# A change to a kernel

A Trainium2 kernel in raw Bass for eight cores. Each change is traced through the code before it is run; then its result is given, and at the end why.

## The inputs

From the reference program:

~~~python
kernel_name = 'mk_seq_postln_d1_jaxref_2048_932df3'
def setup_inputs(seed: int = 0):
    np.random.seed(seed)
    _w = jnp.asarray
    def _L0_attn_setup():
        import jax, jax.numpy as jnp
        import numpy as np
        B, S, D = (2, 2048, 2048)
        H, KVH, DH = (16, 4, 128)
        WIN = 128
        THETA = 10000.0
        def _rotate_half(t):
            half = t.shape[-1] // 2
            return jnp.concatenate([-t[..., half:], t[..., :half]], axis=-1)
        def _rope_tables(seq_len, head_dim, theta, dtype):
            inv_freq = 1.0 / theta ** (jnp.arange(0, head_dim, 2, dtype=jnp.float32) / head_dim)
            freqs = jnp.arange(seq_len, dtype=jnp.float32)[:, None] * inv_freq[None, :]
            cos = jnp.repeat(jnp.cos(freqs), 2, axis=-1).astype(dtype)
            sin = jnp.repeat(jnp.sin(freqs), 2, axis=-1).astype(dtype)
            return (cos[None, :, None, :], sin[None, :, None, :])
        key = jax.random.key(seed)
        ks = jax.random.split(key, 5)
        return {'x': jax.random.normal(ks[0], (B, S, D), dtype=jnp.float32), 'Wq': jax.random.normal(ks[1], (H * DH, D), dtype=jnp.float32) * 0.02, 'Wk': jax.random.normal(ks[2], (KVH * DH, D), dtype=jnp.float32) * 0.02, 'Wv': jax.random.normal(ks[3], (KVH * DH, D), dtype=jnp.float32) * 0.02, 'Wo': jax.random.normal(ks[4], (D, H * DH), dtype=jnp.float32) * 0.02}
    _L0_attn_in = _L0_attn_setup()
    def _L0_ffn_setup():
        import jax, jax.numpy as jnp
        import numpy as np
        _FP4_LUT = jnp.array([0.0, 0.5, 1.0, 1.5, 2.0, 3.0, 4.0, 6.0, -0.0, -0.5, -1.0, -1.5, -2.0, -3.0, -4.0, -6.0], dtype=jnp.float32)
        GROUP_SIZE = 128
        EPS = 1e-06
        def _dequant_fp4(packed_i32, scales_f16, group_size):
            out_f, in_p = packed_i32.shape
            w = packed_i32.astype(jnp.uint32)
            shifts = jnp.arange(8, dtype=jnp.uint32) * 4
            nib = w[:, :, None] >> shifts & jnp.uint32(15)
            vals = _FP4_LUT[nib.astype(jnp.int32)].reshape(out_f, in_p * 8)
            s = scales_f16.astype(jnp.float32).T
            s_full = jnp.repeat(s, group_size, axis=1)
            return vals * s_full
        key = jax.random.key(seed)
        k1, k2, k3, k4, k5 = jax.random.split(key, 5)
        B, S, H, I = (4, 2048, 2048, 5632)
        x = jax.random.normal(k1, (B, S, H), dtype=jnp.float32)
        gate_up_packed = jax.random.randint(k2, (2 * I, H // 8), 0, 2147483647, dtype=jnp.int32)
        gate_up_scales = jax.random.uniform(k3, (H // GROUP_SIZE, 2 * I), dtype=jnp.float32).astype(jnp.float16)
        down_packed = jax.random.randint(k4, (H, I // 8), 0, 2147483647, dtype=jnp.int32)
        down_scales = jax.random.uniform(k5, (I // GROUP_SIZE, H), dtype=jnp.float32).astype(jnp.float16)
        return {'x': x, 'gate_up_packed': gate_up_packed, 'gate_up_scales': gate_up_scales, 'down_packed': down_packed, 'down_scales': down_scales}
    _L0_ffn_in = _L0_ffn_setup()
    _d = {
        "L0_attn_x": _L0_attn_in["x"],
        "L0_attn_Wq": _L0_attn_in["Wq"],
        "L0_attn_Wk": _L0_attn_in["Wk"],
        "L0_attn_Wv": _L0_attn_in["Wv"],
        "L0_attn_Wo": _L0_attn_in["Wo"],
        "L0_ffn_gate_up_packed": _L0_ffn_in["gate_up_packed"],
        "L0_ffn_gate_up_scales": _L0_ffn_in["gate_up_scales"],
        "L0_ffn_down_packed": _L0_ffn_in["down_packed"],
        "L0_ffn_down_scales": _L0_ffn_in["down_scales"],
    }
    _x0 = _d["L0_attn_x"]
    _d["L0_attn_x"] = jax.random.normal(jax.random.fold_in(jax.random.key(seed), 1), (4, 4096, 2048), dtype=_x0.dtype)
    del _x0
    return _d
~~~

## The kernel

This version passes the check below. Parts that the changes do not touch are left out, as marked.

~~~python
import numpy as np
import ml_dtypes
import concourse.bass as bass
import concourse.mybir as mybir
from concourse.bass_utils import run_bass_kernel_spmd
F32 = mybir.dt.float32
BF16 = mybir.dt.bfloat16
F16 = mybir.dt.float16
U16 = mybir.dt.uint16
AF = mybir.ActivationFunctionType
ALU = mybir.AluOpType
AX = mybir.AxisListType
BF = ml_dtypes.bfloat16
S = 4096
D = 2048
NH, KVH, DH = 16, 4, 128
II = 5632
NT = 16
SCALE = float(DH ** -0.5)
UP14 = float(2.0 ** 14)
NEG = -1e30
ORD = [13, 15, 14, 12, 11, 10, 9, 8, 7, 6, 5, 4, 3, 2, 1, 0]
NBLK = [min(2 * i + 3, 32) for i in range(NT)]
pi_d = np.array([4 * (p % 512) + p // 512 for p in range(D)])
pi_j = np.array([4 * (p % 1408) + p // 1408 for p in range(II)])
JOBS = []
for _kind, _sp in [("KV", 0), ("KV", 1), ("Q", 0), ("Q", 1)] + [
        (_k, _s) for _s in range(2, 8) for _k in ("KV", "Q")]:
# ... lines 29 to 35 left out
NJ = len(JOBS)
ROPE_RANK = []
# ... lines 38 to 41 left out
NROPE = _n
JOB_END = {}
for _n, _j in enumerate(JOBS):
    JOB_END[(_j[0], _j[1])] = _n + 1
ROPES_BY = {k: ROPE_RANK[e - 1] + 1 for k, e in JOB_END.items() if k[0] != "V"}
NU = 4 * NT
NROW = 4 * NU
U_BLK = [NBLK[ORD[u // 4]] for u in range(NU)]
U_CH = [(n + 7) // 8 for n in U_BLK]
U_PAIR = [(n + 1) // 2 for n in U_BLK]
CH0 = [0]
for _r in range(NROW):
    CH0.append(CH0[-1] + U_CH[_r // 4])
PAIR0 = [0]
for _u in range(NU):
    PAIR0.append(PAIR0[-1] + U_PAIR[_u])
NPAIR = PAIR0[-1]
PAIR_UNIT = [u for u in range(NU) for _ in range(U_PAIR[u])]
def on_dve(g):
    return g % 8 in (1, 4, 7)
DVE_EV, ACT_EV = [0], [0]
for _g in range(NPAIR):
    DVE_EV.append(DVE_EV[-1] + on_dve(_g))
    ACT_EV.append(ACT_EV[-1] + (not on_dve(_g)))
def pieces(n):
    if n <= 17:
        return [(0, 128 * n)]
    return [(0, 2048), (2048, 128 * n)]
PLAN = []
for _s in range(NROW + 9):
    q = [("Q", c) for c in range(U_CH[_s // 4])] if _s < NROW else []
    p = []
    if _s >= 5:
        u, quarter = divmod(_s - 5, 4)
        if u < NU:
            a = U_PAIR[u] * quarter // 4
            b = U_PAIR[u] * (quarter + 1) // 4
            p = [("T", PAIR0[u] + x) for x in range(a, b)]
    m = sorted([((i + 0.45) / len(q), e) for i, e in enumerate(q)]
               + [((i + 0.5) / len(p), e) for i, e in enumerate(p)], key=lambda z: z[0])
    row = []
    for _, e in m:
        row.append(e)
        if e[0] == "T" and e[1] >= 2:
            row.append(("A", e[1] - 2))
    if _s == NROW + 8:
        row += [("A", NPAIR - 2), ("A", NPAIR - 1)]
    PLAN.append(row)
NSEQ = 264
LAST = 259
def build_program():
    nc = bass.Bass("TRN2", target_bir_lowering=False)
    def inp(name, shape, dt):
        return nc.dram_tensor(name, shape, dt, kind="ExternalInput").ap()
# ... lines 96 to 99 left out
    wo_in = inp("wo_in", [NH, 128, D], F32)
    tab_in = inp("tab_in", [8, 128, 2, 512], F32)
    masks_in = inp("masks_in", [NT, 128, 2, 128], BF16)
# ... lines 103 to 106 left out
    out_t = nc.dram_tensor("out_t", [NT, 128, D], F32, kind="ExternalOutput").ap()
    qd = nc.dram_tensor("qd", [8, 128, NH, 2, 128], BF16, kind="Internal").ap()
    rd = nc.dram_tensor("rd", [NU, 128, 4], F32, kind="Internal").ap()
    ond = nc.dram_tensor("ond", [NT, 128, NH, 128], BF16, kind="Internal").ap()
    x2d = nc.dram_tensor("x2d", [NT, 128, D], F32, kind="Internal").ap()
    x2Td = nc.dram_tensor("x2Td", [8, 128, 16, 128], BF16, kind="Internal").ap()
    yd = nc.dram_tensor("yd", [8, 128, D], F32, kind="Internal").ap()
    def sb(name, kb, shape, dt):
        return nc.alloc_sbuf_tensor_at(name, shape, dt, offset=16512 + int(kb * 1024))
    Ks = [sb(f"K{s}", 4 * s, [128, 4, 512], BF16) for s in range(8)]
# ... lines 117 to 126 left out
    Pbig = [sb(f"Pbig{b}", 96 + 8 * b, [128, 4096], BF16) for b in range(8)]
    Ssml = [sb(f"Ssml{b}", 64 + 8.5 * b, [128, 2176], F32) for b in range(2)]
    Psml = [sb(f"Psml{b}", 81 + 4.25 * b, [128, 2176], BF16) for b in range(8)]
    Qt = [sb(f"Qt{b}", 160 + 4 * b, [128, NH, 128], BF16) for b in range(2)]
    mask = [sb(f"mask{b}", 168 + 4 * b, [128, 2, 128], BF16) for b in range(2)]
    PTs = [sb(f"PTs{b}", 176 + 2 * b, [128, 2, 512], BF16) for b in range(4)]
    Ost = [sb(f"Ost{b}", 184 + 4 * b, [128, NH, 128], BF16) for b in range(2)]
    Rsb = [sb(f"Rsb{b}", 192 + 2 * b, [128, 128, 4], F32) for b in range(2)]
    WO_KB = [116 + 4 * x for x in range(11)] + [20, 24, 28] + [52, 56]
    wo = [sb(f"wo{h}", WO_KB[h], [128, D], BF16) for h in range(NH)]
    On = [sb(f"On{b}", kb, [128, NH, 128], BF16) for b, kb in enumerate((196, 200, 192))]
# ... lines 138 to 146 left out
    X = [sb(f"X{b}", 40 + 2 * b, [128, 1024], U16) for b in range(4)]
# ... lines 148 to 157 left out
    ident = sb("ident", 206, [128, 128], BF16)
    pswap = sb("pswap", 206.25, [128, 128], BF16)
    mm = sb("mm", 206.5, [128, 4, 4], F32)
    mneg = sb("mneg", 206.5625, [128, 4], F32)
    lp = sb("lp", 206.625, [128, 2, 4, 2], F32)
    lsum = sb("lsum", 206.6875, [128, 2, 4], F32)
    rr = sb("rr", 206.75, [128, 2, 4], F32)
# ... lines 165 to 183 left out
    sem = nc.alloc_semaphore
# ... lines 185 to 190 left out
    dQs = [sem("dQsA"), sem("dQsB")]
    tJ, tSw, aA, vC, vR = sem("tJ"), sem("tSw"), sem("aA"), sem("vC"), sem("vR")
    dQt = [sem("dQtA"), sem("dQtB")]
    dMk = [sem("dMkA"), sem("dMkB")]
    dRw = [sem("dRwA"), sem("dRwB")]
    dRr = [sem("dRrA"), sem("dRrB")]
    dOs = [sem("dOsA"), sem("dOsB")]
    tQK, tT, tAV = sem("tQK"), sem("tT"), sem("tAV")
    vS, vM, vL, vRc, vEv, vO = (sem("vS"), sem("vM"), sem("vL"), sem("vRc"), sem("vEv"),
                                sem("vO"))
    aE, aEv = sem("aE"), sem("aEv")
    dWo = [sem(f"dWo{h}") for h in range(NH)]
# ... lines 203 to 225 left out
    aYr, aZr, aZb, aN = sem("aYr"), sem("aZr"), sem("aZb"), sem("aN")
    def bf(ap):
        return ap.bitcast(BF16)
    def own_blocks(ap):
        return ap.rearrange("p (t o q) -> p t o q", t=2, o=2)[:, :, 1, :]
    def S_row(s):
        return (Sbig if s < 128 else Ssml)[s % 2]
    def P_row(s):
        return (Pbig if s < 128 else Psml)[s % 8]
    EPI = {140 + 9 * j: j for j in range(8)}
    def y_count(p, dg, tt):
        if p == 1 and dg == 3:
            return 28 + tt + 1
        return 4 * (4 * p + dg) + tt // 2 + 1
    with (
        nc.psum_tensor("ps", [128, 4096], F32) as ps,
        nc.Block() as blk,
    ):
        def bank(b):
            return ps[:, 512 * b:512 * b + 512]
        def sbuf2(k):
            return ps[:, 1024 * (k % 2):1024 * (k % 2) + 1024]
        def pt(g):
            return bf(bank(4 + g % 2))
        @blk.tensor
        def _(te):
            te.wait_ge(dCon, 32)
            def swap(j):
                q = ROPE_RANK[j]
                te.wait_ge(aA, j + 1)
                if q >= 2:
                    te.wait_ge(vR, q - 1)
                te.matmul(bank(4 + q % 2), pswap[:], qtmp[q % 2][:],
                          start=True, stop=True).then_inc(tSw, 1)
            for j, (kind, sp, x) in enumerate(JOBS):
# ... lines 261 to 283 left out
                else:
                    for hh in range(2):
                        for c in range(16):
                            ins = te.matmul(out[:, 256 * hh:256 * hh + 256],
                                            wq[:, 2 * x + hh, c, :],
                                            own_blocks(xs[sp % 2][:, c, :]),
                                            start=(c == 0), stop=(c == 15))
                ins.then_inc(tJ, 1)
                if j >= 1 and JOBS[j - 1][0] != "V":
                    swap(j - 1)
            swap(NJ - 1)
            te.wait_ge(aA, NJ)
            te.wait_ge(vR, NROPE)
            for s in range(NROW + 9):
                for kind, e in PLAN[s]:
                    if kind == "Q":
# ... lines 300 to 302 left out
                        if hh == 0 and g == 0 and e == 0:
                            te.wait_ge(dQt[k % 2], 16 * (k // 2 + 1))
                            te.wait_ge(dMk[k % 2], 16 * (k // 2 + 1))
                        if n >= 2:
                            te.wait_ge(vS, n - 1)
                        b1 = min(8 * e + 8, U_BLK[u])
                        for b0 in range(8 * e, b1, 4):
# ... lines 310 to 317 left out
                            for b in masked:
                                c1 = 128 * (b - 8 * e)
                                ins = te.matmul(
                                    sbuf2(n)[:, c1:c1 + 128], ident[:],
                                    mask[k % 2][:, int(b > 0), :],
                                    start=False, stop=(b == masked[-1]))
                        ins.then_inc(tQK, 1)
                    elif kind == "T":
                        u = PAIR_UNIT[e]
                        if e == PAIR0[u]:
                            te.wait_ge(aE, 4 * u + 4)
                        if e >= 2:
                            if on_dve(e - 2):
                                te.wait_ge(vEv, DVE_EV[e - 1])
                            else:
                                te.wait_ge(aEv, ACT_EV[e - 1])
                        b0 = 2 * (e - PAIR0[u])
                        for b in range(b0, min(b0 + 2, U_BLK[u])):
                            for hh in range(4):
                                ins = te.transpose(
                                    pt(e)[:, 512 * (b - b0) + 128 * hh:
                                          512 * (b - b0) + 128 * hh + 128],
                                    P_row(4 * u + hh)[:, 128 * b:128 * b + 128], ident[:])
                        ins.then_inc(tT, 1)
                    else:
                        u = PAIR_UNIT[e]
                        if on_dve(e):
                            te.wait_ge(vEv, DVE_EV[e + 1])
                        else:
                            te.wait_ge(aEv, ACT_EV[e + 1])
                        if e == PAIR0[u] and u >= 2:
                            te.wait_ge(vO, u - 1)
                        b0 = 2 * (e - PAIR0[u])
                        for b in range(b0, min(b0 + 2, U_BLK[u])):
                            ins = te.matmul(bank(6 + u % 2),
                                            Vs[b // 4][:, b % 4, 128 * (u % 4):
                                                       128 * (u % 4) + 128],
                                            PTs[e % 4][:, b - b0, :],
                                            start=(b == 0), stop=(b == U_BLK[u] - 1))
                        ins.then_inc(tAV, 1)
            def x2_transposes(k):
                te.wait_ge(aXb, k + 1)
                for c in range(16):
                    dst = bf(bank(4 * (k % 2) + 2 + c // 8))
                    ins = te.transpose(dst[:, 128 * (c % 8):128 * (c % 8) + 128],
                                       x2b[k % 2][:, 128 * c:128 * c + 128], ident[:])
                    if c % 8 == 7:
                        ins.then_inc(tXT, 1)
# ... lines 366 to 441 left out
        def _(sc):
            for j, (kind, sp, x) in enumerate(JOBS):
                q = ROPE_RANK[j]
                sc.wait_ge(tJ, j + 1)
                if kind == "V":
                    sc.activation(Vs[sp][:, x, :], bank(j % 4), AF.Copy).then_inc(aA, 1)
                else:
                    if q >= 2:
                        sc.wait_ge(tSw, q - 1)
                    sc.activation(qtmp[q % 2][:], bank(j % 4), AF.Copy).then_inc(aA, 1)
            def exp_piece(s, x):
                u, hh = divmod(s, 4)
                a, b = pieces(U_BLK[u])[x]
                last = x == len(pieces(U_BLK[u])) - 1
                if x == 0:
                    sc.wait_ge(vM, s + 1)
                    if s == 128:
                        sc.wait_ge(aE, 128)
                    if hh == 0 and u >= 2:
                        sc.wait_ge(tT, PAIR0[u - 1])
                        sc.wait_ge(vRc, u - 1)
                ins = sc.activation(P_row(s)[:, a:b], S_row(s)[:, a:b], AF.Exp,
                                    bias=mneg[:, s % 4:s % 4 + 1], scale=-1.0,
                                    accum_out=lp[:, u % 2, hh, x:x + 1])
                if last:
                    ins.then_inc(aE, 1)
            for s in range(NROW + 9):
                todo = list(range(len(pieces(U_BLK[(s - 1) // 4])))) if 1 <= s <= NROW else []
                if todo:
                    exp_piece(s - 1, todo.pop(0))
                seen = 0
                for kind, e in PLAN[s]:
                    if kind != "T" or on_dve(e):
                        continue
                    if seen == 1 and todo:
                        exp_piece(s - 1, todo.pop(0))
                    seen += 1
                    sc.wait_ge(tT, e + 1)
                    if e >= 4:
                        sc.wait_ge(tAV, e - 3)
                    w = 512 * min(2, U_BLK[PAIR_UNIT[e]] - 2 * (e - PAIR0[PAIR_UNIT[e]]))
                    sc.activation(PTs[e % 4][:].rearrange("p a b -> p (a b)")[:, :w],
                                  pt(e)[:, :w], AF.Copy).then_inc(aEv, 1)
                if todo:
                    exp_piece(s - 1, todo.pop(0))
            def x2_cast(k):
                sc.wait_ge(vX2, k + 1)
                if k >= 2:
                    sc.wait_ge(tXT, 2 * (k - 1))
                sc.activation(x2b[k % 2][:], r1[k % 2][:], AF.Copy).then_inc(aXb, 1)
            def x2T_evac(k):
                if k >= 10:
                    sc.wait_ge(dX2s[k % 2], 16 * ((k - 8) // 2))
                for half in range(2):
                    sc.wait_ge(tXT, 2 * k + half + 1)
                    if k < 8:
                        dst = x2T[:, 8 * half:8 * half + 8, 128 * k:128 * k + 128]
                    else:
                        dst = x2s[k % 2][:, 8 * half:8 * half + 8, :]
                    src = bf(bank(4 * (k % 2) + 2 + half))
                    sc.activation(dst, src.rearrange("p (c q) -> p c q", q=128),
                                  AF.Copy).then_inc(aXT, 1)
            def x2_rstd(k):
                sc.wait_ge(vVi, k + 1)
                sc.activation(rstd[:, k % 2:k % 2 + 1], vi[:, k % 2:k % 2 + 1],
                              AF.Sqrt).then_inc(aRs, 1)
# ... lines 508 to 511 left out
            def y_squares(tt, dg):
                sc.wait_ge(vY if tt % 2 and dg < 3 else aY, y_count(1, dg, tt))
                q = 8 * dg + tt
                if q >= 1:
                    sc.wait_ge(aYq, q)
                sc.activation(junk[:], yres[tt][:, 512 * dg:512 * dg + 512], AF.Square,
                              accum_out=yq[:, tt, dg:dg + 1]).then_inc(aYq, 1)
            def y_rstd(j):
                if j is None:
                    sc.wait_ge(vYi, 1)
                    sc.activation(yr[:], yi[:], AF.Sqrt).then_inc(aYr, 1)
                else:
                    sc.wait_ge(vYi, j + 2)
                    sc.activation(yr[:, j:j + 1], yi[:, j:j + 1], AF.Sqrt).then_inc(aYr, 1)
            def normalise(p, j):
                gj = 8 * p + j
                dst = yep[j % 2] if p == 0 else yres[j]
                sc.wait_ge(vZi, gj + 1)
                sc.activation(zr[:, j % 2:j % 2 + 1], zi[:, j % 2:j % 2 + 1],
                              AF.Sqrt).then_inc(aZr, 1)
                sc.wait_ge(aZr, gj + 1)
                sc.activation(zbi[:, j % 2:j % 2 + 1], zn[:, j % 2:j % 2 + 1], AF.Copy,
                              scale=zr[:, j % 2:j % 2 + 1]).then_inc(aZb, 1)
                sc.wait_ge(aZb, gj + 1)
                sc.activation(dst[:], dst[:], AF.Identity, bias=zbi[:, j % 2:j % 2 + 1],
                              scale=zr[:, j % 2:j % 2 + 1]).then_inc(aN, 1)
# ... lines 538 to 580 left out
        def _(v):
            for j, (kind, sp, x) in enumerate(JOBS):
# ... lines 583 to 608 left out
                v.tensor_tensor(dst, src, tmp, ALU.add).then_inc(vR, 1)
            v.wait_ge(tJ, NJ)
            def o_evac(u):
                k, g = divmod(u, 4)
                v.wait_ge(tAV, PAIR0[u + 1])
                v.wait_ge(dRr[u % 2], 16 * (u // 2 + 1))
                if g == 0 and k >= 2:
                    v.wait_ge(dOs[k % 2], 16 * (k // 2))
                v.tensor_tensor(Ost[k % 2][:, 4 * g:4 * g + 4, :],
                                bank(6 + u % 2).rearrange("p (h q) -> p h q", h=4),
                                Rsb[u % 2][:].rearrange("p q h -> p h q"),
                                ALU.mult).then_inc(vO, 1)
            def l_recip(u):
                if u >= 2:
                    v.wait_ge(dRw[u % 2], 16 * (u // 2))
                v.wait_ge(vL, u + 1)
                v.reciprocal(rr[:, u % 2, :], lsum[:, u % 2, :]).then_inc(vRc, 1)
            for s in range(NROW + 9):
                u, hh = divmod(s, 4)
                need_l = s >= 5 and (s - 5) % 4 == 0 and (s - 5) // 4 < NU
                if need_l:
                    ul = (s - 5) // 4
                    np_ = len(pieces(U_BLK[ul]))
                    v.wait_ge(aE, 4 * ul + 4)
                    v.tensor_reduce(lsum[:, ul % 2, :], lp[:, ul % 2, :, :np_], AX.X,
                                    ALU.add).then_inc(vL, 1)
                for kind, e in PLAN[s]:
                    if kind == "Q":
                        n = CH0[s] + e
                        wid = 128 * (min(8 * e + 8, U_BLK[u]) - 8 * e)
                        if e == 0 and s >= 2:
                            v.wait_ge(aE, s - 1)
                        v.wait_ge(tQK, n + 1)
                        v.tensor_scalar(S_row(s)[:, 1024 * e:1024 * e + wid],
                                        sbuf2(n)[:, :wid], -SCALE, None, ALU.mult, ALU.min,
                                        accum_out=mm[:, s % 4, e:e + 1]).then_inc(vS, 1)
                    elif kind == "T" and on_dve(e):
                        v.wait_ge(tT, e + 1)
                        if e >= 4:
                            v.wait_ge(tAV, e - 3)
                        w = 512 * min(2, U_BLK[PAIR_UNIT[e]] - 2 * (e - PAIR0[PAIR_UNIT[e]]))
                        v.tensor_copy(PTs[e % 4][:].rearrange("p a b -> p (a b)")[:, :w],
                                      pt(e)[:, :w]).then_inc(vEv, 1)
# ... lines 652 to 658 left out
                if s < NROW:
                    v.wait_ge(vS, CH0[s + 1])
                    v.tensor_reduce(mneg[:, s % 4:s % 4 + 1], mm[:, s % 4, :U_CH[u]], AX.X,
                                    ALU.min).then_inc(vM, 1)
# ... lines 663 to 716 left out
            def y_stats(dg):
                for tt in range(8):
                    v.wait_ge(vY if tt % 2 else aY, y_count(0, dg, tt))
                    v.bn_stats(yb[:, tt, dg, :], yst[tt][:]).then_inc(vYb, 1)
# ... lines 721 to 733 left out
            def y_scale_last(j):
                v.wait_ge(aYq, 25 + j)
                v.tensor_reduce(ya[:, j:j + 1], yq[:, j, :], AX.X, ALU.add).then_inc(vYa, 1)
                v.wait_ge(vYa, j + 1)
                v.tensor_scalar(ye[:, j:j + 1], ya[:, j:j + 1], 1.0 / D, 1e-6, ALU.mult,
                                ALU.add).then_inc(vYe, 1)
                v.wait_ge(vYe, j + 2)
                v.reciprocal(yi[:, j:j + 1], ye[:, j:j + 1]).then_inc(vYi, 1)
# ... lines 742 to 754 left out
            def z_stats(p, j):
                gj = 8 * p + j
                z = yep[j % 2] if p == 0 else yres[j]
                v.wait_ge(vZ, gj + 1)
                for dg in range(4):
                    ins = v.bn_stats(zb[:, j % 2, dg, :], z[:, 512 * dg:512 * dg + 512])
                ins.then_inc(vZb, 1)
# ... lines 762 to 831 left out
        def _(gp):
            for c in range(4):
                gp.dma_start(out=xs[0][:, 4 * c:4 * c + 4, :], in_=x_in[0, c]
                             ).then_inc(dX0[c], 16)
                gp.dma_start(out=wk[:, 4 * c:4 * c + 4, :], in_=wk_in[c]
                             ).then_inc(dWk[c], 16)
            gp.dma_start(out=wv[:], in_=wv_in[:, :, :]).then_inc(dWv, 16)
            gp.dma_start(out=xs[1][:].rearrange("p (a c) q -> p a c q", a=4),
                         in_=x_in[1].rearrange("a p c q -> p a c q")).then_inc(dX[1], 16)
            for c in range(4):
                gp.dma_start(out=wq[:, 4 * c:4 * c + 4, :, :], in_=wq_in[c]
                             ).then_inc(dWq[c], 16)
            for sp in range(2, 8):
                gp.wait_ge(tJ, JOB_END[("Q", sp - 2)])
                gp.dma_start(out=xs[sp % 2][:].rearrange("p (a c) q -> p a c q", a=4),
                             in_=x_in[sp].rearrange("a p c q -> p a c q")
                             ).then_inc(dX[sp % 2], 16)
            gp.wait_ge(tQK, CH0[128])
            gp.wait_ge(tT, PAIR0[32])
            gp.wait_ge(tAV, PAIR0[32])
            for h in range(NH):
                gp.dma_start(out=wo[h][:], in_=wo_in[h]).then_inc(dWo[h], 16)
        @blk.sync
        def _(sy):
            sy.dma_start(out=ident[:], in_=ident_in[:, :]).then_inc(dCon, 16)
            sy.dma_start(out=pswap[:], in_=pswap_in[:, :]).then_inc(dCon, 16)
            for sp in range(2):
                sy.dma_start(out=tab[sp][:], in_=tab_in[sp]).then_inc(dTab[sp], 16)
            def load_q(k):
                i = ORD[k]
                for b in range(2):
                    sy.wait_ge(dQs[b], 16 * (4 * (i // 2 + 1)))
                if k >= 2:
                    sy.wait_ge(tQK, CH0[16 * (k - 1)])
                sy.dma_start(out=Qt[k % 2][:], in_=qd[i // 2][:, :, i % 2, :]
                             ).then_inc(dQt[k % 2], 16)
                sy.dma_start(out=mask[k % 2][:], in_=masks_in[i]).then_inc(dMk[k % 2], 16)
            for j, (kind, sp, x) in enumerate(JOBS):
                if kind == "Q":
                    n = 8 * sp + x
                    sy.wait_ge(vR, ROPE_RANK[j] + 1)
                    sy.dma_start(out=qd[sp][:, 2 * x:2 * x + 2, :, :], in_=Qst[n % 2][:]
                                 ).then_inc(dQs[n % 2], 16)
                    if x == 7 and sp + 2 < 8:
                        sy.dma_start(out=tab[sp % 2][:], in_=tab_in[sp + 2]
                                     ).then_inc(dTab[sp % 2], 16)
                if kind == "Q" and sp == 7 and x == 0:
                    sy.wait_ge(tJ, JOB_END[("Q", 6)])
                    load_q(0)
            load_q(1)
            for u in range(NU):
                k, g = divmod(u, 4)
                sy.wait_ge(vRc, u + 1)
                sy.dma_start(out=rd[u], in_=rr[:, u % 2, :]).then_inc(dRw[u % 2], 16)
                sy.wait_ge(dRw[u % 2], 16 * (u // 2 + 1))
                if u >= 2:
                    sy.wait_ge(vO, u - 1)
                else:
                    sy.wait_ge(vR, NROPE)
                sy.dma_start(out=Rsb[u % 2][:],
                             in_=rd[u].unsqueeze(0).broadcast_to([128, 128, 4])
                             ).then_inc(dRr[u % 2], 16)
                if g == 3 and k + 2 < NT:
                    load_q(k + 2)
                if g == 1 and k >= 1:
                    sy.wait_ge(vO, 4 * k)
                    sy.dma_start(out=ond[k - 1], in_=Ost[(k - 1) % 2][:]
                                 ).then_inc(dOs[(k - 1) % 2], 16)
            def load_on(k):
                sy.wait_ge(dOs[k % 2], 16 * (k // 2 + 1))
                if k >= 3:
                    sy.wait_ge(tWo, 2 * (k - 2))
                sy.dma_start(out=On[k % 3][:], in_=ond[k]).then_inc(dOr[k % 3], 16)
            def load_xres(k):
                if k >= 2:
                    sy.wait_ge(vW, 4 * (k - 1))
                sy.dma_start(out=xres[k % 2][:], in_=xres_in[ORD[k]]
                             ).then_inc(dXr[k % 2], 16)
            def load_unit(t):
                if t >= 4:
                    sy.wait_ge(vDec, t - 3)
                sy.dma_start(out=X[t % 4][:], in_=units_in[t % 132]).then_inc(dU[t % 4], 16)
            load_on(0)
            load_on(1)
            sy.wait_ge(tQK, CH0[NROW])
            load_xres(0)
            load_xres(1)
            sy.wait_ge(vO, NU)
            sy.dma_start(out=ond[15], in_=Ost[1][:]).then_inc(dOs[1], 16)
            load_on(2)
# ... lines 922 to 937 left out
            def load_ep(j):
                if j >= 1:
                    sy.wait_ge(vZ, j)
                else:
                    for tt in range(8):
                        sy.wait_ge(dY[tt], 64)
                if j >= 2:
                    sy.wait_ge(dOut[j % 2], 16 * (j // 2))
                sy.dma_start(out=yep[j % 2][:], in_=yd[j]).then_inc(dYe[j % 2], 16)
                sy.dma_start(out=x2e[:], in_=x2d[j]).then_inc(dXe, 16)
# ... lines 948 to 989 left out
def _rope_tables():
    inv_freq = 1.0 / (10000.0 ** (np.arange(0, DH, 2, dtype=np.float32) / DH))
    freqs = np.arange(S, dtype=np.float32)[:, None] * inv_freq[None, :]
    cos = np.repeat(np.cos(freqs), 2, axis=-1).astype(np.float32).T.copy()
    sin = np.repeat(np.sin(freqs), 2, axis=-1).astype(np.float32).T.copy()
    sin_eff = sin.copy()
    sin_eff[:64] *= -1.0
    return cos, sin_eff
def _positions(par):
    return list(range(32)) if par else [31] + list(range(31))
def _masks(par):
    out = np.zeros((NT, 128, 2, 128), np.float32)
    tri = np.where(np.arange(128)[None, :] <= np.arange(128)[:, None], 0.0, NEG)
    pos = _positions(par)
    for i in range(NT):
        t = 2 * i + par
        for p in range(NBLK[i]):
            if pos[p] <= t:
                continue
            assert p in (0, NBLK[i] - 1)
            out[i, :, int(p > 0), :] = tri if pos[p] == t + 1 else NEG
    return out.astype(BF)
# ... lines 1012 to 1018 left out
    wo = np.asarray(L0_attn_Wo, dtype=np.float32)
# ... lines 1020 to 1081 left out
~~~

## The check

Each version is built for the chip and then run in the instruction-level simulator with its race detector on. The run must end, and the outputs must be finite and agree with the reference within bounds. A version can fail by a data race, a semaphore race, a deadlock, NaN or inf, wrong values, a read of memory that it has not written, or a refusal by the build. The simulator fills memory that was never written with NaN and refuses most reads of bytes that still belong to an earlier tile. The race detector takes semaphore waits and drains, with what follows from them, as order. Queue order serves between TensorE's matmuls and transposes, except in the row-tile case below; on another engine it does not order a compute instruction's write after an earlier compute instruction's read, whatever the distance. It also counts as data races, when nothing orders them, two engines on one PSUM bank and 32-partition quadrant, reads included; two matmuls from different row tiles of one tiling mode into one bank and quadrant; and two Pool instructions in which different Q7 cores both read or both write the same 16 partitions, the cores being counted from each operand's start partition. A wait on an engine's compute instruction covers its earlier compute instructions. Most reads of SBUF or PSUM bytes last written under another tensor's name are refused, padding included.

## Change 1, to the kernel above

~~~diff
--- before.py
+++ after.py
@@ -57,36 +57,19 @@
     PAIR0.append(PAIR0[-1] + U_PAIR[_u])
 NPAIR = PAIR0[-1]
 PAIR_UNIT = [u for u in range(NU) for _ in range(U_PAIR[u])]
-def on_dve(g):
-    return g % 8 in (1, 4, 7)
-DVE_EV, ACT_EV = [0], [0]
-for _g in range(NPAIR):
-    DVE_EV.append(DVE_EV[-1] + on_dve(_g))
-    ACT_EV.append(ACT_EV[-1] + (not on_dve(_g)))
-def pieces(n):
-    if n <= 17:
-        return [(0, 128 * n)]
-    return [(0, 2048), (2048, 128 * n)]
 PLAN = []
-for _s in range(NROW + 9):
+for _s in range(NROW + 10):
     q = [("Q", c) for c in range(U_CH[_s // 4])] if _s < NROW else []
     p = []
-    if _s >= 5:
-        u, quarter = divmod(_s - 5, 4)
-        if u < NU:
-            a = U_PAIR[u] * quarter // 4
-            b = U_PAIR[u] * (quarter + 1) // 4
-            p = [("T", PAIR0[u] + x) for x in range(a, b)]
+    if _s >= 7:
+        u, third = divmod(_s - 7, 4)
+        if u < NU and third < 3:
+            a = U_PAIR[u] * third // 3
+            b = U_PAIR[u] * (third + 1) // 3
+            p = [("A", PAIR0[u] + x) for x in range(a, b)]
     m = sorted([((i + 0.45) / len(q), e) for i, e in enumerate(q)]
                + [((i + 0.5) / len(p), e) for i, e in enumerate(p)], key=lambda z: z[0])
-    row = []
-    for _, e in m:
-        row.append(e)
-        if e[0] == "T" and e[1] >= 2:
-            row.append(("A", e[1] - 2))
-    if _s == NROW + 8:
-        row += [("A", NPAIR - 2), ("A", NPAIR - 1)]
-    PLAN.append(row)
+    PLAN.append([e for _, e in m])
 NSEQ = 264
 LAST = 259
 def build_program():
@@ -106,7 +89,7 @@
     units_in = inp("units_in", [132, 128, 1024], U16)
     out_t = nc.dram_tensor("out_t", [NT, 128, D], F32, kind="ExternalOutput").ap()
     qd = nc.dram_tensor("qd", [8, 128, NH, 2, 128], BF16, kind="Internal").ap()
-    rd = nc.dram_tensor("rd", [NU, 128, 4], F32, kind="Internal").ap()
+    rd = nc.dram_tensor("rd", [NU, 4, 128], F32, kind="Internal").ap()
     ond = nc.dram_tensor("ond", [NT, 128, NH, 128], BF16, kind="Internal").ap()
     x2d = nc.dram_tensor("x2d", [NT, 128, D], F32, kind="Internal").ap()
     x2Td = nc.dram_tensor("x2Td", [8, 128, 16, 128], BF16, kind="Internal").ap()
@@ -124,17 +107,18 @@
     qtmp = [sb(f"qtmp{b}", 202 + b, [128, 512], BF16) for b in range(2)]
     Qst = [sb(f"Qst{b}", 204 + b, [128, 2, 2, 128], BF16) for b in range(2)]
     Sbig = [sb(f"Sbig{b}", 64 + 16 * b, [128, 4096], F32) for b in range(2)]
-    Pbig = [sb(f"Pbig{b}", 96 + 8 * b, [128, 4096], BF16) for b in range(8)]
+    Pbig = [sb(f"Pbig{b}", 96 + 8 * b, [128, 4096], BF16) for b in range(3)]
+    Tbig = [sb(f"Tbig{b}", kb, [128, 4, 32, 128], BF16) for b, kb in enumerate((120, 169))]
     Ssml = [sb(f"Ssml{b}", 64 + 8.5 * b, [128, 2176], F32) for b in range(2)]
-    Psml = [sb(f"Psml{b}", 81 + 4.25 * b, [128, 2176], BF16) for b in range(8)]
+    Psml = [sb(f"Psml{b}", 81 + 4.25 * b, [128, 2176], BF16) for b in range(3)]
+    Tsml = [sb(f"Tsml{b}", kb, [128, 4, 17, 128], BF16) for b, kb in enumerate((94, 169))]
     Qt = [sb(f"Qt{b}", 160 + 4 * b, [128, NH, 128], BF16) for b in range(2)]
-    mask = [sb(f"mask{b}", 168 + 4 * b, [128, 2, 128], BF16) for b in range(2)]
-    PTs = [sb(f"PTs{b}", 176 + 2 * b, [128, 2, 512], BF16) for b in range(4)]
-    Ost = [sb(f"Ost{b}", 184 + 4 * b, [128, NH, 128], BF16) for b in range(2)]
-    Rsb = [sb(f"Rsb{b}", 192 + 2 * b, [128, 128, 4], F32) for b in range(2)]
-    WO_KB = [116 + 4 * x for x in range(11)] + [20, 24, 28] + [52, 56]
+    mask = [sb(f"mask{b}", 168 + 0.5 * b, [128, 2, 128], BF16) for b in range(2)]
+    Ost = [sb(f"Ost{b}", 152 + 4 * b, [128, NH, 128], BF16) for b in range(2)]
+    Rsb = [sb(f"Rsb{b}", 201 + 2 * b, [128, 4, 128], F32) for b in range(2)]
+    WO_KB = [112 + 4 * x for x in range(10)] + [20, 24, 28] + [52, 56, 60]
     wo = [sb(f"wo{h}", WO_KB[h], [128, D], BF16) for h in range(NH)]
-    On = [sb(f"On{b}", kb, [128, NH, 128], BF16) for b, kb in enumerate((196, 200, 192))]
+    On = [sb(f"On{b}", kb, [128, NH, 128], BF16) for b, kb in enumerate((196, 192, 200))]
     xres = [sb(f"xres{b}", 8 * b, [128, D], F32) for b in range(2)]
     r1 = [sb(f"r1{b}", 160 + 8 * b, [128, D], F32) for b in range(2)]
     x2b = [sb(f"x2b{b}", 176 + 4 * b, [128, D], BF16) for b in range(2)]
@@ -159,8 +143,7 @@
     pswap = sb("pswap", 206.25, [128, 128], BF16)
     mm = sb("mm", 206.5, [128, 4, 4], F32)
     mneg = sb("mneg", 206.5625, [128, 4], F32)
-    lp = sb("lp", 206.625, [128, 2, 4, 2], F32)
-    lsum = sb("lsum", 206.6875, [128, 2, 4], F32)
+    lp = sb("lp", 206.625, [128, 2, 4], F32)
     rr = sb("rr", 206.75, [128, 2, 4], F32)
     sb1 = sb("sb1", 206.8125, [128, 2, 4, 6], F32)
     mv = sb("mv", 207.0, [128, 2, 2], F32)
@@ -195,10 +178,10 @@
     dRw = [sem("dRwA"), sem("dRwB")]
     dRr = [sem("dRrA"), sem("dRrB")]
     dOs = [sem("dOsA"), sem("dOsB")]
-    tQK, tT, tAV = sem("tQK"), sem("tT"), sem("tAV")
-    vS, vM, vL, vRc, vEv, vO = (sem("vS"), sem("vM"), sem("vL"), sem("vRc"), sem("vEv"),
-                                sem("vO"))
-    aE, aEv = sem("aE"), sem("aEv")
+    dPT = [sem(f"dPT{h}") for h in range(4)]
+    tQK, tAV = sem("tQK"), sem("tAV")
+    vS, vM, vRc, vO = sem("vS"), sem("vM"), sem("vRc"), sem("vO")
+    aE = sem("aE")
     dWo = [sem(f"dWo{h}") for h in range(NH)]
     dOr = [sem(f"dOr{b}") for b in range(3)]
     dXr = [sem("dXrA"), sem("dXrB")]
@@ -231,7 +214,9 @@
     def S_row(s):
         return (Sbig if s < 128 else Ssml)[s % 2]
     def P_row(s):
-        return (Pbig if s < 128 else Psml)[s % 8]
+        return (Pbig if s < 128 else Psml)[s % 3]
+    def T_unit(u):
+        return (Tbig if u < 32 else Tsml)[u % 2]
     EPI = {140 + 9 * j: j for j in range(8)}
     def y_count(p, dg, tt):
         if p == 1 and dg == 3:
@@ -244,9 +229,7 @@
         def bank(b):
             return ps[:, 512 * b:512 * b + 512]
         def sbuf2(k):
-            return ps[:, 1024 * (k % 2):1024 * (k % 2) + 1024]
-        def pt(g):
-            return bf(bank(4 + g % 2))
+            return ps[:, 1024 * (k % 3):1024 * (k % 3) + 1024]
         @blk.tensor
         def _(te):
             te.wait_ge(dCon, 32)
@@ -294,7 +277,7 @@
             swap(NJ - 1)
             te.wait_ge(aA, NJ)
             te.wait_ge(vR, NROPE)
-            for s in range(NROW + 9):
+            for s in range(NROW + 10):
                 for kind, e in PLAN[s]:
                     if kind == "Q":
                         u, hh = divmod(s, 4)
@@ -303,8 +286,8 @@
                         if hh == 0 and g == 0 and e == 0:
                             te.wait_ge(dQt[k % 2], 16 * (k // 2 + 1))
                             te.wait_ge(dMk[k % 2], 16 * (k // 2 + 1))
-                        if n >= 2:
-                            te.wait_ge(vS, n - 1)
+                        if n >= 3:
+                            te.wait_ge(vS, n - 2)
                         b1 = min(8 * e + 8, U_BLK[u])
                         for b0 in range(8 * e, b1, 4):
                             w = 128 * (min(b0 + 4, b1) - b0)
@@ -322,37 +305,19 @@
                                     mask[k % 2][:, int(b > 0), :],
                                     start=False, stop=(b == masked[-1]))
                         ins.then_inc(tQK, 1)
-                    elif kind == "T":
+                    else:
                         u = PAIR_UNIT[e]
                         if e == PAIR0[u]:
-                            te.wait_ge(aE, 4 * u + 4)
-                        if e >= 2:
-                            if on_dve(e - 2):
-                                te.wait_ge(vEv, DVE_EV[e - 1])
-                            else:
-                                te.wait_ge(aEv, ACT_EV[e - 1])
-                        b0 = 2 * (e - PAIR0[u])
-                        for b in range(b0, min(b0 + 2, U_BLK[u])):
-                            for hh in range(4):
-                                ins = te.transpose(
-                                    pt(e)[:, 512 * (b - b0) + 128 * hh:
-                                          512 * (b - b0) + 128 * hh + 128],
-                                    P_row(4 * u + hh)[:, 128 * b:128 * b + 128], ident[:])
-                        ins.then_inc(tT, 1)
-                    else:
-                        u = PAIR_UNIT[e]
-                        if on_dve(e):
-                            te.wait_ge(vEv, DVE_EV[e + 1])
-                        else:
-                            te.wait_ge(aEv, ACT_EV[e + 1])
-                        if e == PAIR0[u] and u >= 2:
-                            te.wait_ge(vO, u - 1)
+                            for h in range(4):
+                                te.wait_ge(dPT[h], 16 * (u + 1))
+                            if u >= 2:
+                                te.wait_ge(vO, u - 1)
                         b0 = 2 * (e - PAIR0[u])
                         for b in range(b0, min(b0 + 2, U_BLK[u])):
                             ins = te.matmul(bank(6 + u % 2),
                                             Vs[b // 4][:, b % 4, 128 * (u % 4):
                                                        128 * (u % 4) + 128],
-                                            PTs[e % 4][:, b - b0, :],
+                                            T_unit(u)[:, :, b, :],
                                             start=(b == 0), stop=(b == U_BLK[u] - 1))
                         ins.then_inc(tAV, 1)
             def x2_transposes(k):
@@ -449,41 +414,21 @@
                     if q >= 2:
                         sc.wait_ge(tSw, q - 1)
                     sc.activation(qtmp[q % 2][:], bank(j % 4), AF.Copy).then_inc(aA, 1)
-            def exp_piece(s, x):
+            for s in range(NROW):
                 u, hh = divmod(s, 4)
-                a, b = pieces(U_BLK[u])[x]
-                last = x == len(pieces(U_BLK[u])) - 1
-                if x == 0:
-                    sc.wait_ge(vM, s + 1)
-                    if s == 128:
-                        sc.wait_ge(aE, 128)
-                    if hh == 0 and u >= 2:
-                        sc.wait_ge(tT, PAIR0[u - 1])
-                        sc.wait_ge(vRc, u - 1)
-                ins = sc.activation(P_row(s)[:, a:b], S_row(s)[:, a:b], AF.Exp,
-                                    bias=mneg[:, s % 4:s % 4 + 1], scale=-1.0,
-                                    accum_out=lp[:, u % 2, hh, x:x + 1])
-                if last:
-                    ins.then_inc(aE, 1)
-            for s in range(NROW + 9):
-                todo = list(range(len(pieces(U_BLK[(s - 1) // 4])))) if 1 <= s <= NROW else []
-                if todo:
-                    exp_piece(s - 1, todo.pop(0))
-                seen = 0
-                for kind, e in PLAN[s]:
-                    if kind != "T" or on_dve(e):
-                        continue
-                    if seen == 1 and todo:
-                        exp_piece(s - 1, todo.pop(0))
-                    seen += 1
-                    sc.wait_ge(tT, e + 1)
-                    if e >= 4:
-                        sc.wait_ge(tAV, e - 3)
-                    w = 512 * min(2, U_BLK[PAIR_UNIT[e]] - 2 * (e - PAIR0[PAIR_UNIT[e]]))
-                    sc.activation(PTs[e % 4][:].rearrange("p a b -> p (a b)")[:, :w],
-                                  pt(e)[:, :w], AF.Copy).then_inc(aEv, 1)
-                if todo:
-                    exp_piece(s - 1, todo.pop(0))
+                n = 128 * U_BLK[u]
+                sc.wait_ge(vM, s + 1)
+                if s >= 3:
+                    sc.wait_ge(dPT[(s - 3) % 4], 16 * ((s - 3) // 4 + 1))
+                if hh == 0 and u >= 2:
+                    sc.wait_ge(vRc, u - 1)
+                if s == 128:
+                    sc.wait_ge(aE, 128)
+                    for h in range(4):
+                        sc.wait_ge(dPT[h], 16 * 32)
+                sc.activation(P_row(s)[:, :n], S_row(s)[:, :n], AF.Exp,
+                              bias=mneg[:, s % 4:s % 4 + 1], scale=-1.0,
+                              accum_out=lp[:, u % 2, hh:hh + 1]).then_inc(aE, 1)
             def x2_cast(k):
                 sc.wait_ge(vX2, k + 1)
                 if k >= 2:
@@ -616,22 +561,18 @@
                     v.wait_ge(dOs[k % 2], 16 * (k // 2))
                 v.tensor_tensor(Ost[k % 2][:, 4 * g:4 * g + 4, :],
                                 bank(6 + u % 2).rearrange("p (h q) -> p h q", h=4),
-                                Rsb[u % 2][:].rearrange("p q h -> p h q"),
+                                Rsb[u % 2][:],
                                 ALU.mult).then_inc(vO, 1)
             def l_recip(u):
+                v.wait_ge(aE, 4 * u + 4)
                 if u >= 2:
                     v.wait_ge(dRw[u % 2], 16 * (u // 2))
-                v.wait_ge(vL, u + 1)
-                v.reciprocal(rr[:, u % 2, :], lsum[:, u % 2, :]).then_inc(vRc, 1)
-            for s in range(NROW + 9):
+                v.reciprocal(rr[:, u % 2, :], lp[:, u % 2, :]).then_inc(vRc, 1)
+            for s in range(NROW + 10):
                 u, hh = divmod(s, 4)
                 need_l = s >= 5 and (s - 5) % 4 == 0 and (s - 5) // 4 < NU
                 if need_l:
                     ul = (s - 5) // 4
-                    np_ = len(pieces(U_BLK[ul]))
-                    v.wait_ge(aE, 4 * ul + 4)
-                    v.tensor_reduce(lsum[:, ul % 2, :], lp[:, ul % 2, :, :np_], AX.X,
-                                    ALU.add).then_inc(vL, 1)
                 for kind, e in PLAN[s]:
                     if kind == "Q":
                         n = CH0[s] + e
@@ -642,13 +583,6 @@
                         v.tensor_scalar(S_row(s)[:, 1024 * e:1024 * e + wid],
                                         sbuf2(n)[:, :wid], -SCALE, None, ALU.mult, ALU.min,
                                         accum_out=mm[:, s % 4, e:e + 1]).then_inc(vS, 1)
-                    elif kind == "T" and on_dve(e):
-                        v.wait_ge(tT, e + 1)
-                        if e >= 4:
-                            v.wait_ge(tAV, e - 3)
-                        w = 512 * min(2, U_BLK[PAIR_UNIT[e]] - 2 * (e - PAIR0[PAIR_UNIT[e]]))
-                        v.tensor_copy(PTs[e % 4][:].rearrange("p a b -> p (a b)")[:, :w],
-                                      pt(e)[:, :w]).then_inc(vEv, 1)
                     elif kind == "A" and e + 1 == PAIR0[PAIR_UNIT[e] + 1]:
                         o_evac(PAIR_UNIT[e])
                     if need_l:
@@ -846,11 +780,39 @@
                 gp.dma_start(out=xs[sp % 2][:].rearrange("p (a c) q -> p a c q", a=4),
                              in_=x_in[sp].rearrange("a p c q -> p a c q")
                              ).then_inc(dX[sp % 2], 16)
-            gp.wait_ge(tQK, CH0[128])
-            gp.wait_ge(tT, PAIR0[32])
-            gp.wait_ge(tAV, PAIR0[32])
-            for h in range(NH):
-                gp.dma_start(out=wo[h][:], in_=wo_in[h]).then_inc(dWo[h], 16)
+            for u in range(NU):
+                k, g = divmod(u, 4)
+                gp.wait_ge(vRc, u + 1)
+                gp.dma_start(out=rd[u].rearrange("h q -> q h"), in_=rr[:, u % 2, :]
+                             ).then_inc(dRw[u % 2], 16)
+                gp.wait_ge(dRw[u % 2], 16 * (u // 2 + 1))
+                if u >= 2:
+                    gp.wait_ge(vO, u - 1)
+                else:
+                    gp.wait_ge(vR, NROPE)
+                    gp.wait_ge(dQs[0], 512)
+                    gp.wait_ge(dQs[1], 512)
+                gp.dma_start(out=Rsb[u % 2][:],
+                             in_=rd[u].unsqueeze(0).broadcast_to([128, 4, 128])
+                             ).then_inc(dRr[u % 2], 16)
+                if g == 3 and k + 2 < NT:
+                    i = ORD[k + 2]
+                    gp.wait_ge(tQK, CH0[16 * (k + 1)])
+                    gp.dma_start(out=Qt[k % 2][:], in_=qd[i // 2][:, :, i % 2, :]
+                                 ).then_inc(dQt[k % 2], 16)
+                    gp.dma_start(out=mask[k % 2][:], in_=masks_in[i]).then_inc(dMk[k % 2], 16)
+                if g == 2 and k >= 1:
+                    gp.wait_ge(vO, 4 * k)
+                    gp.dma_start(out=ond[k - 1], in_=Ost[(k - 1) % 2][:]
+                                 ).then_inc(dOs[(k - 1) % 2], 16)
+                if u == 34:
+                    gp.wait_ge(tQK, CH0[128])
+                    gp.wait_ge(tAV, PAIR0[32])
+                    gp.wait_ge(dPT[3], 512)
+                    for h in range(NH):
+                        gp.dma_start(out=wo[h][:], in_=wo_in[h]).then_inc(dWo[h], 16)
+            gp.wait_ge(vO, NU)
+            gp.dma_start(out=ond[15], in_=Ost[1][:]).then_inc(dOs[1], 16)
         @blk.sync
         def _(sy):
             sy.dma_start(out=ident[:], in_=ident_in[:, :]).then_inc(dCon, 16)
@@ -861,8 +823,6 @@
                 i = ORD[k]
                 for b in range(2):
                     sy.wait_ge(dQs[b], 16 * (4 * (i // 2 + 1)))
-                if k >= 2:
-                    sy.wait_ge(tQK, CH0[16 * (k - 1)])
                 sy.dma_start(out=Qt[k % 2][:], in_=qd[i // 2][:, :, i % 2, :]
                              ).then_inc(dQt[k % 2], 16)
                 sy.dma_start(out=mask[k % 2][:], in_=masks_in[i]).then_inc(dMk[k % 2], 16)
@@ -879,24 +839,14 @@
                     sy.wait_ge(tJ, JOB_END[("Q", 6)])
                     load_q(0)
             load_q(1)
-            for u in range(NU):
-                k, g = divmod(u, 4)
-                sy.wait_ge(vRc, u + 1)
-                sy.dma_start(out=rd[u], in_=rr[:, u % 2, :]).then_inc(dRw[u % 2], 16)
-                sy.wait_ge(dRw[u % 2], 16 * (u // 2 + 1))
-                if u >= 2:
-                    sy.wait_ge(vO, u - 1)
-                else:
-                    sy.wait_ge(vR, NROPE)
-                sy.dma_start(out=Rsb[u % 2][:],
-                             in_=rd[u].unsqueeze(0).broadcast_to([128, 128, 4])
-                             ).then_inc(dRr[u % 2], 16)
-                if g == 3 and k + 2 < NT:
-                    load_q(k + 2)
-                if g == 1 and k >= 1:
-                    sy.wait_ge(vO, 4 * k)
-                    sy.dma_start(out=ond[k - 1], in_=Ost[(k - 1) % 2][:]
-                                 ).then_inc(dOs[(k - 1) % 2], 16)
+            for s in range(NROW):
+                u, hh = divmod(s, 4)
+                n = U_BLK[u]
+                sy.wait_ge(aE, s + 1)
+                if hh == 0 and u >= 2:
+                    sy.wait_ge(tAV, PAIR0[u - 1])
+                sy.dma_start_transpose(out=T_unit(u)[:, hh, :n, :], in_=P_row(s)[:, :128 * n]
+                                       ).then_inc(dPT[hh], 16)
             def load_on(k):
                 sy.wait_ge(dOs[k % 2], 16 * (k // 2 + 1))
                 if k >= 3:
@@ -917,7 +867,6 @@
             load_xres(0)
             load_xres(1)
             sy.wait_ge(vO, NU)
-            sy.dma_start(out=ond[15], in_=Ost[1][:]).then_inc(dOs[1], 16)
             load_on(2)
             for t in range(4):
                 load_unit(t)
~~~

### Trace

1. Hunks in order.
 - PLAN loses T entries and places A entries on steps 4u+7 to 4u+9, over NROW+10 steps.
 - `rd` becomes [NU, 4, 128].
 - SBUF: three P buffers, new `Tbig`/`Tsml`; `mask`, `Ost`, `Rsb`, `WO_KB`, `On` move; `lp` shrinks and `lsum` goes.
 - Semaphores: `dPT[4]` is new; `tT`, `vL`, `vEv`, `aEv` go.
 - PSUM: `sbuf2` rotates over three pairs, banks 0-5; `pt` goes.
 - TensorE: transposes go and A reads `T_unit`.
 - ScalarE: one exp per row.
 - VectorE: reciprocal straight from `lp`, PTs copies gone.
 - Pool: takes over rd, Rsb, later Qt/mask, ond and wo.
 - Sync: issues `dma_start_transpose` per row.

2. PLAN. For u=0, U_BLK is 29 and U_PAIR 15: thirds 0-5, 5-10, 10-15 at s=7, 8, 9. For u=63, U_PAIR is 2: counts 0, 1, 1 at s=259, 260, 261, inside 266. Step 4u+10 holds no A, so A indices stay ascending and each `tAV` increment keeps its index.

3. SBUF map in KB. Sbig 64-96, Pbig 96-120, Tbig0 120-152 (4*32*128*2 = 32 KB), Ost 152-160, Qt 160-168, masks 168-169, Tbig1 169-201, Rsb 201-205. In the small phase: Ssml 64-81, Psml 81-93.75, Tsml0 94-111, Tsml1 169-186. Nothing live together overlaps. Rsb crosses `qtmp` and Qst[0]; the first two units close that with `gp.wait_ge(vR, NROPE)` and both `dQs` at 512 (32 stores each). Exact phase-1 offsets are left out, but TensorE starts QK only after `aA, NJ` and `vR, NROPE`, so new attention writers follow the projections. The early mask[0] load keeps its place, and mask[1] loads after the last Q rope.

4. Does the third PSUM pair conflict? Chunk n reuses n-3's pair and `te.wait_ge(vS, n - 2)` covers evacuations 0 to n-3. Chunk 2 enters banks 4-5, last used by swap and rope, after `vR, NROPE`. AV has banks 6-7. For unit u it waits `vO, u - 1`, which is evacuation u-2.

5. Is a P row overwritten during its transpose? Row s uses slot s%3. Row 3 waits `dPT[0] >= 16`; row 100 waits `dPT[1] >= 16*25`, exactly row 97 (unit 24, hh 1); row 255 waits `dPT[0] >= 1024`, row 252. Row s+4's exp follows row s+1's transpose, and row s's completion was demanded by exp s+3. Thus two increments of one dPT cannot both be outstanding, and intermediate counts cannot satisfy a wait wrongly.

6. Transpose contents: in [128 q, 128n], out [128 key, n, 128 q], bf16, sync queue, SBUF destination, 128 partitions, starts that are multiples of 32 bytes (16512, 4.25 KB and 1 KB steps). The Trainium skill permits this and warns about two transpose streams; the printed code has only sync's. Operand `T_unit(u)[:, :, b, :]` gives [128, 4, 128], 512 columns ordered head then query, as PTs had it. Bytes beyond n are never read.

7. T reuse: `sy.wait_ge(tAV, PAIR0[u - 1])` at hh 0 covers AV through u-2. AV(u) waits all four dPT at 16*(u+1). Both directions close.

8. Switch at row 128. VectorE writes Ssml0 after `aE >= 127` (row 126, Sbig0) and Ssml1 after 128. ScalarE writes Psml[2] after `aE, 128` and all dPT at 512, so Sbig1 and every Pbig are idle. Row 128's transpose to Tsml0 needs aE 129, which inherits those waits. Tsml1 at u=33 waits `tAV, PAIR0[32]`, covering Tbig1's last reader, u=31.

9. Wo at u=34: regions 112-152, 20-32, 52-64. Pbig[2] (112-120) was last transposed as row 125, hh 1, whereas the direct wait names dPT[3]. Is row 125 covered? `tAV, PAIR0[32]` is, since AV(31) waited all four dPT. Tbig0 is covered by AV(30). Small tiles have at most 17 blocks, so Ks[5..7] are idle after `tQK, CH0[128]`. The owner of 60-64 and other residual-stage buffers lies in lines left out and is not guessed at.

10. Denominator. Exp writes `lp[:, u%2, hh]`; reciprocal waits `aE, 4*u+4`; exp of unit u+2 waits `vRc, u+1`. `rr` reuse waits dRw. The rd store writes element (h,q) from rr[q,h], and Rsb broadcasts [4,128], matching the evacuation. The Trainium skill makes a strided last dim one descriptor per element: slow, 512 elements, not illegal. The read-back waits dRw's full count, and Rsb reuse waits `vO, u - 1`.

11. Deadlock. l_recip(u) is at step 4u+5, o_evac(u) at 4u+9. Pool unit u waits o_evac(u-2), at step 4u+1. At u=7 it loads tile 3 after CH0[32]; tile 3 starts at row 48. Ond k-1 goes at g=2 after vO 4k, while o_evac needs it at tile k+1. Exp row 4u+3 needs row 4u's transpose, which needs AV(u-2), issued by step 4u+1. At s=257 PLAN holds one A of unit 62, so the in-loop l_recip branch is entered; its dRr follows l_recip(62) at 253. No cycle appears.

12. Tail. On[0] 196-200 and On[1] 192-196 lie in Tbig1 but above Tsml1; sync has passed tAV for unit 61. On[2] 200-204 crosses Rsb and loads after `vO, NU`. r1 and x2b cross Tsml1; their producers follow o_evac(63) on VectorE, which waited all tAV. Ond[15] goes out on Pool after vO NU, and load_on(15) waits dOs[1] at 128. Banks 4-5 in the projection follow the On loads, which follow aE 256 and therefore all vS.

13. Weighing: every printed suspicion closes. The riskiest new access is exp overwriting a P slot that a transpose DMA reads, closed by `sc.wait_ge(dPT[(s - 3) % 4], ...)`. What remains is hidden buffers and builder acceptance of the transpose and strided store. The forecast is a pass.

Verdict before the run: it passes the check (chance of passing: 77 in 100).

### Result

The version was refused by the build.

~~~text
ValueError: Your last dimension for rd ap.ap=[[1, 128], [128, 4]] isn't contiguous! This results in O(n) DMAs for 1 element each. Fix or silence with `dma_start(..., allow_slow_non_contiguous=True)` or `with nc.allow_non_contiguous_dma(reason=...)`, which add [1, 1] padding
  line 1001, in kernel: nc = build_program()
  line 765, in build_program: @blk.gpsimd
  line 786, in _: gp.dma_start(out=rd[u].rearrange("h q -> q h"), in_=rr[:, u % 2, :]
~~~

## Trying a fix

The build refuses the Pool store `gp.dma_start(out=rd[u].rearrange("h q -> q h"), in_=rr[:, u % 2, :]`. Change 1 made `rd` [NU, 4, 128], so the view walks 128 queries at step 1 and then 4 heads at step 128, as `[[1, 128], [128, 4]]` shows. Its last dimension has a step of 128 elements, giving 512 one-element pieces. Step 10 saw this stride but took it as legal. The repair here is to supply contiguous last dimensions for both the store and the read-back, without the silencing flag. Rearranging only the read-back would move the stride there. Storing query-major rows of four heads, keeping that order in `Rsb`, and permuting in VectorE's read supplies both. No other printed change has such a strided DRAM view.

~~~diff
--- before.py
+++ after.py
@@ -90,5 +90,5 @@
     out_t = nc.dram_tensor("out_t", [NT, 128, D], F32, kind="ExternalOutput").ap()
     qd = nc.dram_tensor("qd", [8, 128, NH, 2, 128], BF16, kind="Internal").ap()
-    rd = nc.dram_tensor("rd", [NU, 4, 128], F32, kind="Internal").ap()
+    rd = nc.dram_tensor("rd", [NU, 128, 4], F32, kind="Internal").ap()
     ond = nc.dram_tensor("ond", [NT, 128, NH, 128], BF16, kind="Internal").ap()
     x2d = nc.dram_tensor("x2d", [NT, 128, D], F32, kind="Internal").ap()
@@ -116,5 +116,5 @@
     mask = [sb(f"mask{b}", 168 + 0.5 * b, [128, 2, 128], BF16) for b in range(2)]
     Ost = [sb(f"Ost{b}", 152 + 4 * b, [128, NH, 128], BF16) for b in range(2)]
-    Rsb = [sb(f"Rsb{b}", 201 + 2 * b, [128, 4, 128], F32) for b in range(2)]
+    Rsb = [sb(f"Rsb{b}", 201 + 2 * b, [128, 128, 4], F32) for b in range(2)]
     WO_KB = [112 + 4 * x for x in range(10)] + [20, 24, 28] + [52, 56, 60]
     wo = [sb(f"wo{h}", WO_KB[h], [128, D], BF16) for h in range(NH)]
@@ -562,5 +562,5 @@
                 v.tensor_tensor(Ost[k % 2][:, 4 * g:4 * g + 4, :],
                                 bank(6 + u % 2).rearrange("p (h q) -> p h q", h=4),
-                                Rsb[u % 2][:],
+                                Rsb[u % 2][:].rearrange("p q h -> p h q"),
                                 ALU.mult).then_inc(vO, 1)
             def l_recip(u):
@@ -784,6 +784,5 @@
                 k, g = divmod(u, 4)
                 gp.wait_ge(vRc, u + 1)
-                gp.dma_start(out=rd[u].rearrange("h q -> q h"), in_=rr[:, u % 2, :]
-                             ).then_inc(dRw[u % 2], 16)
+                gp.dma_start(out=rd[u], in_=rr[:, u % 2, :]).then_inc(dRw[u % 2], 16)
                 gp.wait_ge(dRw[u % 2], 16 * (u // 2 + 1))
                 if u >= 2:
@@ -794,5 +793,5 @@
                     gp.wait_ge(dQs[1], 512)
                 gp.dma_start(out=Rsb[u % 2][:],
-                             in_=rd[u].unsqueeze(0).broadcast_to([128, 4, 128])
+                             in_=rd[u].unsqueeze(0).broadcast_to([128, 128, 4])
                              ).then_inc(dRr[u % 2], 16)
                 if g == 3 and k + 2 < NT:
~~~

Store and broadcast now end in four contiguous floats, and the evacuation reads head then query exactly as the kernel before the change did. `Rsb` stays at 2 KB per buffer, and no semaphore count moves. The refusal stopped the build inside the Pool block, so the sync block's `dma_start_transpose` has not yet been judged, and the moved buffers may meet owners in left-out lines. Those two hidden risks weigh more than the patch. Chance of passing: 64 in 100.

The patched version stopped with an error in the simulator.

~~~text
RuntimeError: Attempt to update semaphore #125 dQtA in software dma but it must start at 0 and instead its value is 16
~~~

### A second try, on top of the first

The first fault is gone: the build passes, and a fault it hid shows. The message says `dQtA`, which is `dQt[0]`, is 16 when a software DMA updates it, but must start at 0. Sync's `load_q(0)` adds those 16 by hardware DMA; the first Pool refill, at u=3 for tile 2, then adds to the same semaphore. Change 1 moved only the refills to Pool. `load_q(1)` does the same to `dQt[1]`, and both calls to `dMk`. The other printed semaphores that Pool DMAs increment have no printed increment from sync. This repair gives each of the four one kind of DMA. Issuing the first two loads from Pool keeps the refills there and every count unchanged; they must follow all `qd` stores and the last rope.

~~~diff
--- before.py
+++ after.py
@@ -781,4 +781,13 @@
                              in_=x_in[sp].rearrange("a p c q -> p a c q")
                              ).then_inc(dX[sp % 2], 16)
+            gp.wait_ge(tJ, NJ)
+            gp.wait_ge(vR, NROPE)
+            gp.wait_ge(dQs[0], 512)
+            gp.wait_ge(dQs[1], 512)
+            for k in range(2):
+                i = ORD[k]
+                gp.dma_start(out=Qt[k][:], in_=qd[i // 2][:, :, i % 2, :]
+                             ).then_inc(dQt[k], 16)
+                gp.dma_start(out=mask[k][:], in_=masks_in[i]).then_inc(dMk[k], 16)
             for u in range(NU):
                 k, g = divmod(u, 4)
@@ -819,11 +828,4 @@
             for sp in range(2):
                 sy.dma_start(out=tab[sp][:], in_=tab_in[sp]).then_inc(dTab[sp], 16)
-            def load_q(k):
-                i = ORD[k]
-                for b in range(2):
-                    sy.wait_ge(dQs[b], 16 * (4 * (i // 2 + 1)))
-                sy.dma_start(out=Qt[k % 2][:], in_=qd[i // 2][:, :, i % 2, :]
-                             ).then_inc(dQt[k % 2], 16)
-                sy.dma_start(out=mask[k % 2][:], in_=masks_in[i]).then_inc(dMk[k % 2], 16)
             for j, (kind, sp, x) in enumerate(JOBS):
                 if kind == "Q":
@@ -835,8 +837,4 @@
                         sy.dma_start(out=tab[sp % 2][:], in_=tab_in[sp + 2]
                                      ).then_inc(dTab[sp % 2], 16)
-                if kind == "Q" and sp == 7 and x == 0:
-                    sy.wait_ge(tJ, JOB_END[("Q", 6)])
-                    load_q(0)
-            load_q(1)
             for s in range(NROW):
                 u, hh = divmod(s, 4)
~~~

All increments of `dQt` and `dMk` now come from Pool DMAs, so each first software update finds 0. Waiting for all jobs, ropes and 32 stores per `dQs` orders the loads after the projection's use of those bytes, and none of these waits needs attention to run, so no cycle arises. The error stopped the simulator at the third tile's load, leaving the phase switch, the wo load at 60 KB and the tail unjudged. Those hold most of the risk. Chance of passing: 62 in 100.

The patched version passed the check.

The run confirms both repairs together, for the simulator and not on a chip. The fault is cured, with more order than needed: the second try's "must follow all `qd` stores and the last rope" is false for `load_q(0)`. `ORD[0]` is 13, so it waited for `JOB_END[("Q", 6)]` and 448 on each `dQs`; its overlap with the last Q jobs is given up. The head-major `rd` and `Rsb` are given up too. None of the three hunks of the second patch was tested alone.

## Why change 1 failed

Two rules decide the case, and both come from the messages. In raw Bass, as here, the builder refuses a plain DMA whose last dimension is not contiguous unless the caller opts in; the Trainium skill's page on DMA bandwidth and descriptors treats such a dimension as one descriptor per element, a matter of cost. Before the change `rd[u]` was [128, 4] and was stored as it stood.

The second rule is that a semaphore has to stand at 0 when a software DMA first adds to it. The Trainium skill says that DMAs issued from GpSimd are software-generated and those from SP hardware-generated, and that a DMA's semaphore should be dedicated and start at 0. Before the change every printed load of `Qt` and `mask` came from sync, so no software DMA touched their semaphores. The builder did not object to the mix; it showed only once the kernel ran in the simulator.

On a chip. The build refuses this version, so no program exists and nothing reaches a chip.

The trace in hindsight. Step 10 reached the very line and misjudged it: "slow, 512 elements, not illegal". The count and the stride were right. What was assumed is that a pattern the skill prices as slow would also be accepted by the builder. Step 13 even names "builder acceptance of the transpose and strided store" as open, then still forecasts a pass. The printed code showed the sign: the new view puts a step of 128 last and passes no opt-in, while the old `sy.dma_start(out=rd[u], in_=rr[:, u % 2, :])` ended on step 1.

The second fault was passed over as well. Step 1 has Pool take over "later Qt/mask", and step 3 says that the "early mask[0] load keeps its place"; neither asks whether one semaphore may serve both engines' DMAs. Step 13's "every printed suspicion closes" therefore does not hold.

Step 1 slips in a detail without effect: Pool does not take over wo, since the loads `gp.dma_start(out=wo[h][:], in_=wo_in[h])` were on Pool before; only their place in the program, their waits and the addresses of `wo` change. Step 5 holds: the exp of row s+4 waits for the transpose of row s+1, and the exp of row s+3 for that of row s. The patched version keeps the DMA transposes, the three P slots and the third PSUM pair, and it passed.

To carry over. When a change transposes a DRAM scratch layout and rearranges a plain DMA's view to suit, write out the [step, count] pairs: in raw Bass a last dimension that isn't contiguous, as with the step of 128 here, is refused by the builder unless the code opts in, by the call's flag or by the context that the message names. When a change moves some of a buffer's DMAs from sync to Pool, list every DMA that adds to their semaphore: it has to be 0 at the first software one.
